# A change to a kernel

A Trainium2 kernel in raw Bass. Each change is traced through the code before it is run; then its result is given, and at the end why.

## The inputs

From the reference program:

~~~python
kernel_name = 'mk_gnn_preln_d4_gnn_r32_1f10a5'
~~~

The reference program's inputs, by name, type and shape:

~~~text
x: float32 [3125, 32]
src: int32 [53125]
dst: int32 [53125]
edge_attr_16: float32 [53125, 16]
edge_type_20: int32 [53125]
L0_gnn_V1: float32 [8, 32, 32]
L0_gnn_a1: float32 [20, 8]
L0_gnn_loop1: float32 [32, 32]
L0_gnn_b1: float32 [32]
L0_gnn_V2: float32 [8, 32, 32]
L0_gnn_a2: float32 [20, 8]
L0_gnn_loop2: float32 [32, 32]
L0_gnn_b2: float32 [32]
L2_gnn_W1f: float32 [80, 64]
L2_gnn_b1f: float32 [64]
L2_gnn_W2f: float32 [64, 32]
L2_gnn_b2f: float32 [32]
L2_gnn_W1b: float32 [80, 64]
L2_gnn_b1b: float32 [64]
L2_gnn_W2b: float32 [64, 32]
L2_gnn_b2b: float32 [32]
L2_gnn_W1n: float32 [64, 64]
L2_gnn_b1n: float32 [64]
L2_gnn_W2n: float32 [64, 32]
L2_gnn_b2n: float32 [32]
L3_gnn_Wq: float32 [32, 32]
L3_gnn_Wk: float32 [32, 32]
L3_gnn_Wv: float32 [32, 32]
L3_gnn_Wo: float32 [32, 32]
~~~

## The kernel

This version passes the check below. Parts that the changes do not touch are left out, as marked.

~~~python
from contextlib import ExitStack
import concourse.bass as bass
from concourse import mybir
ALU = mybir.AluOpType
ACT = mybir.ActivationFunctionType
F32 = mybir.dt.float32
BF16 = mybir.dt.bfloat16
F16 = mybir.dt.float16
I32 = mybir.dt.int32
U32 = mybir.dt.uint32
AX_X = mybir.AxisListType.X
P = 128
# ... lines 13 to 19 left out
HEADS, DH = 4, 8
# ... lines 21 to 26 left out
G = 8
# ... lines 28 to 36 left out
OW = F + HEADS
BANK = 512
# ... lines 39 to 67 left out
def build(nc, a, out):
# ... lines 69 to 88 left out
    with ctx:
# ... lines 90 to 96 left out
        s = {
            "ident": sb(ctx, "ident", [P, P]),
            "identb": sb(ctx, "identb", [P, P], BF16),
# ... lines 100 to 133 left out
def sort_edges(nc, a, s, d, sb, ps, sem):
    with ExitStack() as st:
# ... lines 136 to 142 left out
        with ExitStack() as st2:
# ... lines 144 to 159 left out
            pcnt = ps(st2, "p_counts", [P, BANK])
            pcol = ps(st2, "p_column", [P, BANK])
            pdb = ps(st2, "p_block_of_tile", [P, BANK])
# ... lines 163 to 170 left out
            with nc.Block() as block:
# ... lines 172 to 185 left out
                def _(pool):
                    pool.memset(s["ident"][:], 0.0).then_inc(consts, 1)
                    pool.memset(s["identb"][:], 0.0).then_inc(consts, 1)
# ... lines 189 to 197 left out
                    for m in (s["ident"], s["identb"]):
# ... lines 199 to 265 left out
                def _(pe):
# ... lines 267 to 269 left out
                    pe.matmul(pcnt[:, NB:2 * NB], below[0:EP, :], cnt[:], start=False, stop=True,
                              skip_group_check=True).then_inc(counts_ready, 1)
# ... lines 272 to 408 left out
def table_stage(nc, a, s, d, sb, ps, sem, st, layer, W, w_ready):
    half = R * F // 2
    y = [sb(st, f"message_rows{layer}{i}", [P, R * F]) for i in range(2)]
    pt = [ps(st, f"p_turn{layer}{i}", [P, BANK]) for i in range(2)]
    py = [[ps(st, f"p_message{layer}{i}{j}", [P, BANK]) for j in range(2)] for i in range(2)]
# ... lines 414 to 467 left out
def add_up_pass(nc, s, sb, ps, sem, name, table, index, init, finish):
    with ExitStack() as st:
# ... lines 470 to 472 left out
        acc = ps(st, f"{name}_acc", [P, 2 * BANK])
# ... lines 474 to 476 left out
        with nc.Block() as block:
# ... lines 478 to 502 left out
            def _(pe):
# ... lines 504 to 506 left out
                with pe.Fori(0, ROUNDS) as i:
                    for b in range(BUFS):
# ... lines 509 to 512 left out
                        for t in range(G):
                            col = pe.snap(regs[t], min_val=0, max_val=(NB - 1) * F)
                            last = pe.matmul(acc[:, bass.ds(col, F)], hot[b][:, t, :], rows[b][:, t, :],
                                             start=False, stop=True, skip_group_check=True)
# ... lines 517 to 520 left out
def clear_acc(pe, s, zeros, banks):
    for bank in banks:
        pe.matmul(bank, s["ones"][0:1, :], zeros[0:1, :], start=True, stop=True, skip_group_check=True)
def relational_layers(nc, a, s, d, sb, ps, sem):
    def layer(k, after, load=None, **more):
        with ExitStack() as st0:
            loop = sb(st0, f"w_loop{k}", [F + 1, F])
            loop_in = sem(st0, f"loop_in{k}")
            def init(st, acc):
# ... lines 530 to 535 left out
                def pe_part(pe):
                    pe.wait_ge(loop_in, 32)
                    for b in range(NB):
                        pe.matmul(acc[:, b * F:(b + 1) * F], s["hT"][:, b * P:(b + 1) * P], loop[:],
                                  start=(b * F % BANK == 0), stop=True, skip_group_check=True)
# ... lines 541 to 580 left out
def sum_layer(nc, a, s, d, sb, ps, sem, more):
    G, PT, bufs = 11, 3, 4
# ... lines 583 to 587 left out
    with ExitStack() as st:
        zeros = sb(st, "sum_zeros", [1, BANK])
# ... lines 590 to 595 left out
        with ExitStack() as st2:
            pt = ps(st2, "p_sum_source", [P, BANK])
# ... lines 598 to 629 left out
        with ExitStack() as st2:
# ... lines 631 to 637 left out
            acc = ps(st2, "sum_acc", [P, 2 * BANK])
            pp = [ps(st2, f"p_sum_picked{b}", [P, BANK]) for b in range(2)]
# ... lines 640 to 644 left out
            with nc.Block() as block:
# ... lines 646 to 696 left out
                def _(pe):
# ... lines 698 to 700 left out
                    clear_acc(pe, s, zeros, [acc[:, 0:BANK], acc[:, BANK:2 * BANK]])
                    regs = [pe.alloc_register(f"sum_col{t}") for t in range(G)]
                    with pe.Fori(0, rounds) as i:
                        for b in range(bufs):
# ... lines 705 to 715 left out
                            for t in range(GT):
                                col = pe.snap(regs[t], min_val=0, max_val=(NB - 1) * F)
                                pe.matmul(acc[:, bass.ds(col, F)], hot[b][:, t, :], rows[b][:, t, :],
                                          start=False, stop=True, skip_group_check=True)
                            pe.wait_ge(pick_taken, g + 1)
                            for t in range(PT):
                                col = pe.snap(regs[GT + t], min_val=0, max_val=(NB - 1) * F)
                                for k in range(3):
                                    last = pe.matmul(acc[:, bass.ds(col, F)], hotb[b][:, t, :],
                                                     picked[b % 2][:, (3 * t + k) * F:(3 * t + k + 1) * F],
                                                     start=False, stop=True, skip_group_check=True)
# ... lines 727 to 731 left out
def flow_front(nc, a, s, sb, sem, st):
    f = {
# ... lines 734 to 740 left out
        "zeros": sb(st, "flow_zeros", [1, BANK]),
# ... lines 742 to 790 left out
def flow_layer(nc, a, s, d, sb, ps, sem, front):
    G = 4
    rounds = T // G // BUFS
    stage = stages(rounds)
    with ExitStack() as st:
# ... lines 796 to 798 left out
        accF = ps(st, "flow_acc_fwd", [P, 2 * BANK])
        accB = ps(st, "flow_acc_bwd", [P, 2 * BANK])
        with ExitStack() as st2:
# ... lines 802 to 811 left out
            pOT = ps(st2, "p_onehot_turned", [P, 2 * BANK], BF16)
            pXT = ps(st2, "p_x_turned", [P, BANK])
            pH = ps(st2, "p_hidden", [P, BANK])
            pQ = ps(st2, "p_dst_rows", [P, BANK])
# ... lines 816 to 822 left out
            with nc.Block() as block:
# ... lines 824 to 876 left out
                def _(act):
# ... lines 878 to 886 left out
                    def destinations(i, g, b):
                        act.wait_ge(q_done, g + 1)
                        act.copy(X[b][:, :, F:2 * F], pQ[:, 0:G * F].rearrange("p (t f) -> p t f", f=F))\
# ... lines 890 to 901 left out
                def _(pe):
# ... lines 903 to 905 left out
                    def turn_onehots(i, g, b):
                        pe.wait_ge(hot_ready, g + 1)
                        for t in range(G):
                            last = pe.transpose(pOT[:, t * P:(t + 1) * P], hot[b][:, t, :], s["identb"][:])
                        last.then_inc(ot_done, 1)
                    def pick_destinations(i, g, b, products):
# ... lines 912 to 914 left out
                        for n in products:
                            t, k = divmod(n, 3)
                            last = pe.matmul(pQ[:, t * F:(t + 1) * F], OT[:, t, :],
# ... lines 918 to 937 left out
                    def add_up(i, g, b, products):
                        if products[0] == 0:
                            pe.wait_ge(msg_ready, g + 1)
                        for n in products:
                            t, k = divmod(n, 3)
                            pe.matmul(accF[:, bass.ds(col(b, t), F)], hot[b][:, t, :], top(M[b][:])[:, k, t, 0:F],
                                      start=False, stop=True, skip_group_check=True)
                            for lo, hi in ((0, BANK), (BANK, QJ)):
                                last = pe.matmul(accB[:, lo:hi], S[b][:, t, k, :],
                                                 J[b][:, t, lo:hi], start=False, stop=True, skip_group_check=True)
# ... lines 948 to 953 left out
                    clear_acc(pe, s, zeros, [x[:, i * BANK:(i + 1) * BANK] for x in (accF, accB) for i in range(2)])
# ... lines 955 to 966 left out
        with ExitStack() as st2:
            FT = [sb(st2, f"flow_total_turned{i}", [2 * F, 4 * P]) for i in range(2)]
            HT = sb(st2, "node_hidden", [HID + 1, TURNS * 4 * P])
            px = [ps(st2, f"p_node{i}", [P, BANK]) for i in range(2)]
            po = ps(st2, "p_node_out", [P, 2 * BANK])
# ... lines 972 to 975 left out
            with nc.Block() as block:
# ... lines 977 to 998 left out
                def _(act):
                    for c in range(TURNS):
                        n = min(4, NB - 4 * c) * P
                        act.wait_ge(h_done, c + 1)
                        act.activation(HT[0:HID, 4 * P * c:4 * P * c + n], po[0:HID, (c % 2) * BANK:(c % 2) * BANK + n],
# ... lines 1004 to 1009 left out
                def _(pe):
# ... lines 1011 to 1025 left out
                    for c in range(TURNS):
# ... lines 1027 to 1032 left out
                        pe.matmul(po[0:HID, (c % 2) * BANK:(c % 2) * BANK + n], Wn1[:], FT[c % 2][:, 0:n],
# ... lines 1034 to 1040 left out
def attention_layer(nc, a, s, d, out, sb, ps, sem):
    with ExitStack() as st:
        q = sb(st, "att_q_parts", [P, 3, NB * F])
        Wo = sb(st, "att_wo", [F, F])
        tmax = sb(st, "tile_max", [P, T, HEADS])
        O = sb(st, "tile_sums", [P, T, OW])
        pick = sb(st, "att_pick", [3 * G * HEADS, G * HEADS, P], BF16)
        negb = sb(st, "att_mask_bias", [P, 1])
        w_in = sem(st, "att_weights_in")
        with ExitStack() as st2:
# ... lines 1051 to 1053 left out
            pt = [ps(st2, f"p_att_turn{i}", [P, BANK]) for i in range(2)]
            pp = [ps(st2, f"p_att_qkv{i}", [P, BANK]) for i in range(2)]
# ... lines 1056 to 1058 left out
            with nc.Block() as block:
                @block.gpsimd
                def _(pool):
                    pool.memset(pick[:], 0.0).then_inc(pre, 1)
                    for k in range(3):
                        pool.wait_ge(pre, k + 1)
                        pool.affine_select(out=pick[:], in_=pick[:], compare_op=ALU.not_equal, fill=1.0,
                                           base=-k * G * HEADS, pattern=[[-1, G * HEADS], [0, P]],
# ... lines 1067 to 1106 left out
        with ExitStack() as st2:
# ... lines 1108 to 1114 left out
            sc = [sb(st2, f"att_scores{b}", [P, 3, G, HEADS]) for b in range(BUFS)]
            partT = [sb(st2, f"att_parts_turned{b}", [3 * G * HEADS, P], BF16) for b in range(BUFS)]
            gap = sb(st2, "att_gap", [P, G, HEADS])
            msg = [sb(st2, f"att_messages{b}", [P, 3, G, OW]) for b in range(BUFS)]
            tm = [sb(st2, f"att_tile_max{b}", [P, 3, G, HEADS]) for b in range(BUFS)]
            pOT = ps(st2, "p_att_onehot", [P, 2 * BANK], BF16)
            pQ = ps(st2, "p_att_rows", [P, BANK])
            pP = ps(st2, "p_att_parts", [P, 2 * BANK], BF16)
            pR = [ps(st2, f"p_att_scores{t}", [P, BANK]) for t in range(PR)]
            pO = ps(st2, "p_att_sums", [P, BANK])
# ... lines 1125 to 1134 left out
            with nc.Block() as block:
# ... lines 1136 to 1147 left out
                def _(dve):
# ... lines 1149 to 1157 left out
                    def scores(i, g, b):
# ... lines 1159 to 1161 left out
                        v.done(dve.tensor_tensor(prod[:], pQ[:, 0:G * F].rearrange("p (t f) -> p t f", f=F),
# ... lines 1163 to 1167 left out
                    def maxima(i, g, b, tiles):
                        if tiles[0] == 0:
                            dve.wait_ge(max_kept, g + 1)
                        for t in tiles:
                            dve.wait_ge(score_done, g * G + t + 1)
                            dve.tensor_reduce(tm[b][:, 0, t, :], pR[t % PR][:].rearrange("p (h e) -> p h e", h=HEADS),
# ... lines 1174 to 1177 left out
                    def gaps(i, g, b):
                        dve.wait_ge(rows_done, g + 1)
                        dve.tensor_tensor(gap[:], sc[b][:, 0], pO[:, 0:G * HEADS].rearrange("p (t h) -> p t h", h=HEADS),
                                          ALU.subtract).then_inc(gap_ready, 1)
                    def messages(i, g, b):
                        dve.wait_ge(e_ready, g + 1)
                        v = Steps(dve, mst, g * 2)
                        v.done(dve.tensor_tensor(msg[b][:, 0, :, 0:F].rearrange("p t (h e) -> p t h e", e=DH),
                                                 KV[b][:, :, F:2 * F].rearrange("p t (h e) -> p t h e", e=DH),
                                                 msg[b][:, 0, :, F:OW].unsqueeze(3).to_broadcast([P, G, HEADS, DH]),
# ... lines 1188 to 1196 left out
                        stage(maxima, i, k, 2, range(G // 2, G))
                        stage(maxima_parts, i, k, 2)
                    pipeline(dve, ROUNDS, step, 3)
                @block.scalar
                def _(act):
                    def masks(i, g, b):
                        act.wait_ge(ot_done, g + 1)
                        flat = lambda x: x[:].rearrange("p t e -> p (t e)")
                        act.copy(flat(OT[b]), pOT[:]).then_inc(ot_copied, 1)
                        act.activation(flat(away[b]), pOT[:], ACT.Identity, scale=-NEG, bias=negb[:, 0:1])\
                            .then_inc(ot_copied, 1)
                    def parts(i, g, b):
                        act.wait_ge(parts_turned, g + 1)
                        act.copy(partT[b][:], pP[0:3 * G * HEADS, 0:P]).then_inc(parts_copied, 1)
                    def exponentials(i, g, b):
                        act.wait_ge(gap_ready, g + 1)
                        act.activation(msg[b][:, 0, :, F:OW], gap[:], ACT.Exp).then_inc(e_ready, 1)
                    def keep_maxima(i, g, b):
                        act.wait_ge(max_ready, g * G + G + PR)
                        act.copy(tmax[:, bass.ds(g * G, G), :], tm[b][:, 0]).then_inc(max_kept, 1)
                    def keep_sums(i, g, b):
                        act.wait_ge(o_done, g + 1 + BUFS)
                        act.copy(O[:, bass.ds(g * G, G), :].rearrange("p t w -> p (t w)"), pO[:, 0:G * OW])\
                            .then_inc(o_copied, 1)
                    act.sem_inc(max_kept, BUFS)
                    def step(i, k):
                        stage(exponentials, i, k, 3)
                        stage(masks, i, k, 0)
                        stage(parts, i, k, 1)
                        stage(keep_sums, i, k, 3)
                        stage(keep_maxima, i, k, 2)
                    pipeline(act, ROUNDS, step, 3)
                @block.tensor
                def _(pe):
                    regs = [pe.alloc_register(f"att_col{t}") for t in range(G)]
                    def turn_onehots(i, g, b):
                        pe.wait_ge(hot_ready, g + 1)
                        for t in range(G):
                            last = pe.transpose(pOT[:, t * P:(t + 1) * P], hot[b][:, t, :], s["identb"][:])
                        last.then_inc(ot_done, 1)
                    def load_columns(i, g, b):
                        pe.load(regs, s["dcol"][0:1, 0, bass.ds(g * G, G)])
                    def pick_q(i, g, b, tiles):
                        if tiles[0] == 0:
                            pe.wait_ge(ot_copied, g * 2 + 2)
                        for t in tiles:
                            c = pe.snap(regs[t], min_val=0, max_val=(NB - 1) * F)
                            for k in range(3):
                                last = pe.matmul(pQ[:, t * F:(t + 1) * F], OT[b][:, t, :], top(q[:])[:, k, bass.ds(c, F)],
                                                 start=(k == 0), stop=(k == 2))
                        if tiles[-1] == G - 1:
                            last.then_inc(q_done, 1)
                    def turn_parts(i, g, b):
                        pe.wait_ge(parts_ready, g + 1)
                        pe.sem_inc(go_pe, 1)
                        pe.transpose(pP[0:3 * G * HEADS, 0:P], top(sc[b][:].rearrange("p k t h -> p (k t h)")),
                                     s["identb"][:]).then_inc(parts_turned, 1)
                    def masked_scores(i, g, b, t):
                        if t == 0:
                            pe.wait_ge(parts_copied, g + 1)
                        pe.wait_ge(max_ready, g * G + t + 1)
                        r = pR[t % PR][:].rearrange("p (h e) -> p h e", h=HEADS)
                        pe.matmul(r, s["identb"][:], away[b][:, t, :].unsqueeze(1).to_broadcast([P, HEADS, P]),
                                  start=True, stop=False, skip_group_check=True)
                        for h in range(HEADS):
                            last = pe.matmul(r[:, h, :], pick[:, t * HEADS + h, :], partT[b][:],
                                             start=False, stop=True, skip_group_check=True)
                        last.then_inc(score_done, 1)
                    def pick_maxima(i, g, b):
                        pe.wait_ge(tparts_ready, g + 1)
                        pe.wait_ge(o_copied, g + 1)
                        for t in range(G):
                            for k in range(3):
                                last = pe.matmul(pO[:, t * HEADS:(t + 1) * HEADS], OT[b][:, t, :],
                                                 top(tm[b][:])[:, k, t, :], start=(k == 0), stop=(k == 2))
                        last.then_inc(rows_done, 1)
                    def add_up(i, g, b):
                        pe.wait_ge(mparts_ready, g + 1)
                        for t in range(G):
                            for k in range(3):
# ... lines 1277 to 1293 stand in the diff
                        stage(turn_parts, i, k, 1)
                        stage(load_columns, i, k, 0)
                    pipeline(pe, ROUNDS, step, 3)
        with ExitStack() as st2:
            begin = sb(st2, "block_begins", [P, T])
            end = sb(st2, "block_ends", [P, T])
            dblk = sb(st2, "tile_blocks", [1, T + 1])
            edge = sb(st2, "block_edges", [1, 2 * T])
            m1 = sb(st2, "max_so_far", [P, HEADS, T])
            m2 = sb(st2, "max_of_block", [P, HEADS, T])
            w = sb(st2, "tile_weight", [P, T, HEADS])
            den = sb(st2, "softmax_sum", [P, NB, HEADS])
            att = sb(st2, "attended", [P, NB, F])
            aT = sb(st2, "attended_turned", [F, NP_])
            keep = sb(st2, "block_goes_on", [P, T])
            anyt = sb(st2, "any_tile_rows", [P, NB])
            a3 = sb(st2, "block_sums", [P, NB, OW])
            pa = ps(st2, "p_any_tile", [P, BANK])
            pt = [ps(st2, f"p_att_t{i}", [P, BANK]) for i in range(2)]
            po = ps(st2, "p_att_out", [P, 2 * BANK])
            vs, e_ready, rep, gap, wexp, att_ready, turned, taken, o_done, x_ready, x_out = (
                sem(st2, f"join_{n}") for n in ("steps", "edges_ready", "replicated", "gap_ready", "exp_ready",
                                                "att_ready", "turned", "taken", "out_done",
                                                "x_ready", "x_out"))
            O4 = O[:, :, 0:F].rearrange("p t (h e) -> p t h e", e=DH)
            with nc.Block() as block:
                @block.vector
                def _(dve):
                    v = Steps(dve, vs)
                    v.done(dve.tensor_tensor(s["x"][:], s["x"][:], s["h"][:], ALU.add))
                    v.done(dve.tensor_copy(dblk[:, 0:T], s["dcol"][:, 1, :]))
                    v.done(dve.memset(edge[:], NEG))
                    v.done(dve.tensor_tensor(edge[:, 1:T], dblk[:, 1:T], dblk[:, 0:T - 1], ALU.not_equal))
                    v.done(dve.tensor_scalar(edge[:, 1:T], edge[:, 1:T], NEG, None, ALU.mult))
                    dve.tensor_copy(edge[:, T:2 * T - 1], edge[:, 1:T]).then_inc(e_ready, 1)
                    dve.wait_ge(rep, 1)
                    v.done(dve.tensor_copy(begin[:], po[:, 0:T]))
                    v.done(dve.tensor_copy(end[:], po[:, BANK:BANK + T]))
                    v.done(dve.tensor_scalar(keep[:], begin[:], 0.0, None, ALU.is_equal))
                    v.done(dve.tensor_copy(anyt[:], pa[:, 0:NB]))
                    for h in range(HEADS):
                        last = dve.tensor_tensor_scan(m1[:, h, :], begin[:], tmax[:, :, h], 2 * NEG, ALU.add, ALU.max)
                    v.done(last)
                    for h in range(HEADS):
                        last = dve.tensor_tensor_scan(m2[:, h, ::-1], end[:, ::-1], m1[:, h, ::-1], 2 * NEG,
                                                      ALU.add, ALU.max)
                    v.done(last)
                    dve.tensor_tensor(w[:], tmax[:], m2[:].rearrange("p h t -> p t h"), ALU.subtract).then_inc(gap, 1)
                    dve.wait_ge(wexp, 1)
                    for lo in range(0, T, T // 2):
                        sl = slice(lo, lo + T // 2)
                        dve.tensor_tensor(O4[:, sl], O4[:, sl], w[:, sl].unsqueeze(3)
                                          .to_broadcast([P, T // 2, HEADS, DH]), ALU.mult)
                        v.done(dve.tensor_tensor(O[:, sl, F:OW], O[:, sl, F:OW], w[:, sl], ALU.mult))
                    for c in range(OW):
                        last = dve.tensor_tensor_scan(O[:, :, c], keep[:], O[:, :, c], 0.0, ALU.mult, ALU.add)
                    v.done(last)
                    regs = [dve.alloc_register(f"last_tile{r}") for r in range(NB)]
                    dve.load(regs, s["last_tile"][:])
                    flat = O[:].rearrange("p t w -> p (t w)")
                    for b in range(NB):
                        at = dve.snap(regs[b], min_val=0, max_val=(T - 1) * OW)
                        last = dve.tensor_scalar(a3[:, b, :], flat[:, bass.ds(at, OW)], anyt[:, b:b + 1], None, ALU.mult)
                    v.done(last)
                    v.done(dve.tensor_scalar(den[:], a3[:, :, F:OW], 1.0e-16, None, ALU.max))
                    v.done(dve.reciprocal(den[:], den[:]))
                    dve.tensor_tensor(att[:].rearrange("p b (h e) -> p b h e", e=DH),
                                      a3[:, :, 0:F].rearrange("p b (h e) -> p b h e", e=DH),
                                      den[:].unsqueeze(3).to_broadcast([P, NB, HEADS, DH]), ALU.mult)\
                        .then_inc(att_ready, 1)
                    for c in range(TURNS):
                        n = min(4, NB - 4 * c) * P
                        dve.wait_ge(turned, c + 1)
                        dve.tensor_copy(aT[:, 4 * P * c:4 * P * c + n], pt[c % 2][0:F, 0:n]).then_inc(taken, 1)
                    dve.wait_ge(o_done, 1)
                    dve.tensor_tensor(s["x"][:], po[:, 0:NB * F], s["x"][:], ALU.add).then_inc(x_ready, 1)
                @block.scalar
                def _(act):
                    act.wait_ge(gap, 1)
                    act.activation(w[:], w[:], ACT.Exp).then_inc(wexp, 1)
                @block.tensor
                def _(pe):
# ... lines 1376 to 1378 left out
                    pe.matmul(po[:, BANK:BANK + T], s["ones"][0:1, :], edge[:, T:2 * T], start=True, stop=True)\
# ... lines 1380 to 1418 left out
~~~

## The check

Each version is built for the chip and then run in the instruction-level simulator with its race detector on. The run must end, and the outputs must be finite and agree with the reference within bounds. A version can fail by a data race, a semaphore race, a deadlock, NaN or inf, wrong values, a read of memory that it has not written, or a refusal by the build. The simulator fills memory that was never written with NaN and refuses most reads of bytes that still belong to an earlier tile.

## Change 1, to the kernel above

~~~diff
--- before.py
+++ after.py
@@ -1277,17 +1277,24 @@
                                 last = pe.matmul(pO[:, t * OW:(t + 1) * OW], hot[b][:, t, :], top(msg[b][:])[:, k, t, :],
                                                  start=(k == 0), stop=(k == 2))
                         last.then_inc(o_done, 1)
+                    def stay_busy():
+                        pe.matmul(pQ[:, BANK // 2:BANK], s["identb"][0:3 * G * HEADS, :], pick[:, 0:2, :],
+                                  start=True, stop=True, skip_group_check=True)
                     pe.sem_inc(o_done, BUFS)
                     pe.sem_inc(o_copied, 1)
                     pe.sem_inc(max_ready, PR)
                     def step(i, k):
                         for t in range(G // 2):
+                            stay_busy()
                             stage(masked_scores, i, k, 2, t)
+                            stay_busy()
                             if t == G // 2 - 1:
                                 stage(pick_maxima, i, k, 3)
                             stage(pick_q, i, k, 1, (2 * t, 2 * t + 1))
                         for t in range(G // 2, G):
+                            stay_busy()
                             stage(masked_scores, i, k, 2, t)
+                            stay_busy()
                             if t == G // 2 + 1:
                                 stage(turn_onehots, i, k, 0)
                         stage(add_up, i, k, 3)
~~~

### Trace

1. The single hunk, in order:
 - It defines `stay_busy`: one matmul into `pQ[:, BANK // 2:BANK]`, stationary `s["identb"][0:3 * G * HEADS, :]`, moving `pick[:, 0:2, :]`, `start=True`, no semaphore.
 - First loop of `step`, t=0..3: it is called before and after `stage(masked_scores, i, k, 2, t)`.
 - Second loop, t=4..7: it is called in the same two places.
 - Semaphore counts, buffers and PSUM allocations are unchanged.

2. Operands. G=8 and HEADS=4, so 3·G·HEADS = 96 rows. `identb` is [128,128] BF16; its slice is K=96, M=128. `pick` is `[3 * G * HEADS, G * HEADS, P]` = [96,32,128] BF16; `[:, 0:2, :]` gives 2·128 = 256 moving columns. The output is 128 × 256 fp32, columns 256..511, inside one 2 KiB bank. PE writes PSUM and reads SBUF, so engines and memories are legal. The output is 2-D while the moving operand is 3-D; element counts agree at 256, and no printed line decides a stricter shape check.

3. Are the sources written? `pick` is filled by `pool.memset(pick[:], 0.0)` and three `affine_select` calls in the earlier Block, under the same tile in the outer `st`. `identb` is filled in `sort_edges`, and `masked_scores` reads it too. Both writes precede this Block, so nothing stale is read.

4. Does it overwrite live q rows? `pick_q` writes `pQ[:, t * F:(t + 1) * F]`; F = HEADS·DH = 32, so t=0..7 covers columns 0..255. `stay_busy` covers 256..511. The bytes are disjoint.

5. Does its `start=True` destroy a partial sum? The Trainium skill's PSUM page says `first_mm` clears the written bits of the whole bank on the written quadrants, not data. Each `pick_q` tile runs k=0,1,2 back to back with `start=(k == 0)`. At t=0 the order is busy, masked, busy, pick tiles 0 and 1 whole; t=3 likewise for tiles 6 and 7, with `pick_maxima` ahead of the pick. No call falls between k=0 and k=2, and finished sums keep their data. This closes.

6. Who else touches the bank of `pQ`? DVE does: `dve.tensor_tensor(prod[:], pQ[:, 0:G * F]...` in `scores`, a read released by PE's `q_done`. The skill's PSUM page states that a TensorE write and a VectorE read in one bank and quadrant at the same time collide even at disjoint columns, so column separation gives no shelter.

7. Trip by hand, the first step with stage 1 active (g=0). t=0..2 issue busy calls before q is complete; `scores` for this batch waits for `q_done`, so it has not begun. At t=3, `pick_q(…, (6, 7))` sees tiles[-1]=7 and raises `q_done` to 1. Next on PE comes t=4: `stay_busy()` with no wait whatever. DVE, released by the same increment, may read all 256 columns of `pQ` then. The two accesses have no edge between them.

8. Could a later wait order them? `masked_scores` at t=4 waits `max_ready` for the older batch, and it stands after the first busy call of t=4. In that first step stage 2 is not yet active. `turn_parts` waits `parts_ready`, which follows `scores`, but it is issued at the end of `step`, after all eight calls at t=4..7. Nothing holds PE.

9. Middle trip, all stages active: the call ahead of `masked_scores` at t=4 again follows the `q_done` increment immediately. Later calls follow `max_ready` waits; DVE's order of `scores` and the first half of `maxima` lies in omitted lines. The first call needs none of them. Calls at t=0..3 of the next step are safe, because `turn_parts` of the previous step waited for `parts_ready`. Last trip: the tail steps with stage 1 inactive have no live `scores`, so only the steps before them are exposed.

10. Did the unmodified code have this overlap? `pick_q` next writes the bank only after `turn_parts`' wait for `parts_ready`, so PE stayed off `pQ` throughout the read. The change removes that separation.

11. Semaphores: no increments or waits are added, so counts and deadlock conditions stay as they were.

12. Weighing: bytes, values and accumulation survive. The unordered PE write against the DVE read in the bank of `pQ`, right after `q_done`, recurs in every step with stage 1 live. Forecast: a PSUM bank conflict reported as a data race. The remaining doubts are whether the detector works by bank for disjoint columns, and the mixed operand ranks.

Verdict before the run: it fails with a data race (chance of passing: 20 in 100).

### Result

The version failed with a data race.

~~~text
PsumBankConflict: PSUM bank conflict (core 0): DVE READ(p_att_rows) and the earlier PE WRITE(p_att_rows) both use PSUM bank 1, partitions 0-31, and nothing orders them: the earlier instruction is PE instruction #11670 and engine DVE is only synchronized with PE instructions through #11654.
Prior Instruction I-10151 :  PE Matmult out=[dt.float32@p_att_rows_set+256:[[512, 128], [1, 256]]] in=[dt.bfloat16@att_pick_set:[[4096, 96], [1, 256]], dt.bfloat16@identb_set:[[128, 96], [1, 128]]] start_tensor_calc=True stop_tensor_calc=True tile_size=(128, 128) tile_position=(0, 0) 
Current Instruction I-8790 : DVE TensorTensor wait:S[attp_q_done]>=1 out=[dt.float32@att_products_set:[[256, 128], [1, 256]]] in=[dt.float32@p_att_rows_set:[[512, 128], [1, 256]], dt.float32@att_kv_rows0_set:[[512, 128], [64, 8], [1, 32]]] op=AluOpType.mult  update:S[attp_steps]++1
~~~

## Trying a fix

Step 7 found this fault: DVE `TensorTensor` I-8790, released by `attp_q_done`>=1, reads `p_att_rows` while PE #11670 (I-10151) writes it at +256, and DVE knows PE only through #11654. The calls at t=4..7 need a bank PE owns: `pR[t % PR]` between its `max_ready` wait and `score_done`.

~~~diff
--- before.py
+++ after.py
@@ -1256,4 +1256,7 @@
                             pe.wait_ge(parts_copied, g + 1)
                         pe.wait_ge(max_ready, g * G + t + 1)
+                        if t >= G // 2:
+                            for n in range(2):
+                                stay_busy(pR[t % PR][:, 0:BANK // 2])
                         r = pR[t % PR][:].rearrange("p (h e) -> p h e", h=HEADS)
                         pe.matmul(r, s["identb"][:], away[b][:, t, :].unsqueeze(1).to_broadcast([P, HEADS, P]),
@@ -1278,6 +1281,6 @@
                                                  start=(k == 0), stop=(k == 2))
                         last.then_inc(o_done, 1)
-                    def stay_busy():
-                        pe.matmul(pQ[:, BANK // 2:BANK], s["identb"][0:3 * G * HEADS, :], pick[:, 0:2, :],
+                    def stay_busy(dst=pQ[:, BANK // 2:BANK]):
+                        pe.matmul(dst, s["identb"][0:3 * G * HEADS, :], pick[:, 0:2, :],
                                   start=True, stop=True, skip_group_check=True)
                     pe.sem_inc(o_done, BUFS)
@@ -1293,7 +1296,5 @@
                             stage(pick_q, i, k, 1, (2 * t, 2 * t + 1))
                         for t in range(G // 2, G):
-                            stay_busy()
                             stage(masked_scores, i, k, 2, t)
-                            stay_busy()
                             if t == G // 2 + 1:
                                 stage(turn_onehots, i, k, 0)
~~~

No extra write to `pQ` follows `q_done` in its step; calls at t=0..3 come after the previous `turn_parts` wait for `parts_ready`. In `pR`, the `max_ready` wait covers DVE's last read, and the score matmul with `start=True` then overwrites all 512 columns. No count or allocation changes. Steps without stage 2 lose their second-half calls. The remaining risk is that `parts_ready`, raised in left-out lines, does not cover the read of `pQ`. Chance of passing: 91 in 100.

The patched version passed the check.

The pass confirms that the filler writes are now ordered with DVE in every bank they use. This cures the fault in the simulator; the patched version was not run on a chip. It gives up the second-half calls in steps without stage 2, and the filler before each `max_ready` wait at t=4..7. That `parts_ready` covers the read of `pQ`, and that `max_ready` covers DVE's last read of the `pR` bank, rests on increments in left-out lines; the pass agrees with both.

## Why change 1 failed

The bank decides, not the bytes. The Trainium skill's PSUM page says that a TensorE write and a VectorE read in one bank and quadrant at the same time collide even at disjoint columns, and that colliding readers mostly get wrong data. A chip would therefore be harmed whenever the two overlap in time (not run). Before the change, PE's next write to `pQ` came only after the `parts_ready` wait in `turn_parts`.

The trace in hindsight. The forecast was right. Steps 6 and 7 decided it, and the message shows the first batch. One overstatement stands in step 8, "Nothing holds PE": `turn_onehots`, staged at t=5, may wait for `hot_ready` after four of the eight calls, which does not order those four with `scores`. Steps 8, 9 and 10 take `parts_ready` to follow `scores`; its increment lies in left-out lines, and the pass of the patched version agrees with them. The result settles both open doubts: the matmul built with its moving operand as `[1, 256]`, and the detector works by bank for disjoint columns.

To carry over. When a filler matmul is added to unused columns of a PSUM bank, check that every other engine's read or write of that bank, in the quadrants that the matmul writes, is ordered with it, since disjoint columns give no protection.
